# A change to a kernel

A Trainium2 kernel in Tile for eight cores. Each change is traced through the code before it is run; then its result is given, and at the end why.

## The inputs

From the reference program:

~~~python
kernel_name = 'mk_prb_d1_jaxref_r4_d8c6cd'
~~~

The reference program's inputs, by name, type and shape, before any split over the cores:

~~~text
L0_attn_x: bfloat16 [8, 1024, 256]
L0_attn_in_proj_w: bfloat16 [1160, 256]
L0_attn_conv_w: bfloat16 [640, 4]
L0_attn_conv_b: bfloat16 [640]
L0_attn_dt_bias: bfloat16 [8]
L0_attn_lambda_base: bfloat16 [8, 32]
L0_attn_theta_base: bfloat16 [8, 32]
L0_attn_theta_w1: bfloat16 [256, 48]
L0_attn_theta_w2: bfloat16 [48, 256]
L0_attn_viscosity_eta: bfloat16 [8, 32]
L0_attn_D: bfloat16 [8]
L0_attn_norm_w: bfloat16 [512]
L0_attn_out_proj_w: bfloat16 [256, 512]
L0_ffn_router_w: bfloat16 [256, 8]
L0_ffn_router_b: bfloat16 [8]
L0_ffn_expert_w: bfloat16 [8, 256, 256]
L0_ffn_expert_b: bfloat16 [8, 256]
~~~

## The kernel

This version passes the check below.

~~~python
from contextlib import ExitStack
import concourse.tile as tile
from concourse import mybir
BF = mybir.dt.bfloat16
F32 = mybir.dt.float32
ACT = mybir.ActivationFunctionType
ALU = mybir.AluOpType
AX = mybir.AxisListType
PI = 3.14159265
TWO_PI = 6.283185
INV_2PI = 1.0 / 6.283185307179586
MAGIC = 12582912.0
LIM = 85.0
CORES = ("core_a", "core_b", "hbm")
def input_shard_spec():
    return {"L0_attn_x": (CORES, None, None)}
def bc(ap, axis, n):
    u = ap.unsqueeze(axis)
    shape = list(u.shape)
    shape[axis] = n
    return u.to_broadcast(shape)
def kernel(tc, ins, outs):
    nc = tc.nc
    out = outs[0]
    V, S, G, T, Y = nc.vector, nc.scalar, nc.gpsimd, nc.tensor, nc.sync
    x_d = ins["L0_attn_x"]
    win_d = ins["L0_attn_in_proj_w"]
    cw_d = ins["L0_attn_conv_w"]
    cb_d = ins["L0_attn_conv_b"]
    with ExitStack() as es:
        cp = es.enter_context(tc.sbuf_pool(name="const", bufs=1))
        wpc = es.enter_context(tc.sbuf_pool(name="workc", bufs=2))
        mp = es.enter_context(tc.sbuf_pool(name="mid", bufs=1))
        xpool = es.enter_context(tc.sbuf_pool(name="xpool", bufs=2))
        es.enter_context(tc.manual_schedule())
        early = ExitStack()
        es.callback(early.close)
        ap_ = early.enter_context(tc.sbuf_pool(name="early", bufs=1))
        wpa = early.enter_context(tc.sbuf_pool(name="worka", bufs=2))
        pp = es.enter_context(tc.psum_pool(name="ps", bufs=8))
        dp = es.enter_context(tc.tile_pool(name="dram", bufs=1, space=tile.bass.MemoryType.DRAM))
        es.enter_context(nc.allow_non_contiguous_dma(reason="small parameter loads"))
        es.enter_context(nc.allow_low_precision(reason="bf16 operands"))
        def C(name, shape, dt=BF):
            return cp.tile(shape, dt, name=name)
        def M(name, shape, dt=BF, tag=None):
            return mp.tile(shape, dt, name=name, tag=tag or name)
        def A(name, shape, dt=BF, tag=None):
            return ap_.tile(shape, dt, name=name, tag=tag or name)
        def ps(shape, dt=F32):
            full = pp.tile([128, 512] if dt == F32 else [128, 1024], dt, name="psb", tag="psb")
            n = 1
            for s in shape[1:]:
                n *= s
            ap = full[: shape[0], :n]
            if len(shape) == 3:
                ap = ap.rearrange("p (a b) -> p a b", a=shape[1])
            elif len(shape) == 4:
                ap = ap.rearrange("p (a b c) -> p a b c", a=shape[1], b=shape[2])
            return ap
        x_sb = C("x_sb", [128, 8, 256])
        xv = x_d[0].rearrange("(n p) d -> p n d", p=128)
        xn = M("xn", [128, 8, 256], tag="xn_dg")
        xT = M("xT", [128, 2, 1024], tag="xin_xT")
        wzxT = M("wzxT", [128, 2, 1024])
        t1a = A("t1a", [49, 1024])
        wbk = A("wbk", [128, 4, 256], tag="wbk_bcs")
        wbT = A("wbT", [128, 2, 4, 128], tag="wbT_wo")
        wzx = A("wzx", [128, 8, 256])
        wdt = A("wdt", [8, 256])
        w1 = A("w1", [128, 2, 48])
        w2a = A("w2a", [49, 256])
        wbc = A("wbc", [128, 256])
        cwall = A("cwall", [128, 5, 4])
        etlb = A("etlb", [128, 2, 2])
        cbbc = A("cbbc", [128, 1])
        dtb = A("dtb", [128, 8])
        rw = A("rw", [128, 2, 8])
        rbb = A("rbb", [128, 8])
        db = A("db", [128, 8])
        cbx = M("cbx", [1, 512])
        nw = A("nw", [128, 4])
        ew = C("ew", [128, 2, 8, 256])
        eb = C("eb", [8, 256])
        ident = C("ident", [128, 128])
        ones = C("ones", [128, 128])
        negh = C("negh", [128, 8], F32)
        mask = C("mask", [128, 128])
        dmat = C("dmat", [128, 2, 2, 2, 128])
        ud = C("ud", [128, 2, 2, 2, 1024])
        S.preload_act_table_set("natural_log_exp_and_others")
        Y.dma_start(x_sb[:, 0:4], xv[:, 0:4])
        S.dma_start(x_sb[:, 4:8], xv[:, 4:8])
        Y.dma_start(wdt[:], win_d[1152:1160])
        S.dma_start(cwall[:], cw_d.rearrange("(c p) k -> p c k", p=128))
        Y.dma_start(wbc[:], win_d[1024:1152])
        Y.dma_start(w1[:], ins["L0_attn_theta_w1"].rearrange("(c p) e -> p c e", p=128))
        S.dma_start(rw[:], ins["L0_ffn_router_w"].rearrange("(c p) e -> p c e", p=128))
        Y.dma_start(w2a[:48], ins["L0_attn_theta_w2"][:, :])
        S.dma_start(w2a[48:49], ins["L0_attn_theta_base"].rearrange("h k -> (h k)").unsqueeze(0))
        S.dma_start(etlb[:, 0], ins["L0_attn_viscosity_eta"].rearrange("(c j) k -> (j k) c", j=4))
        S.dma_start(etlb[:, 1], ins["L0_attn_lambda_base"].rearrange("(c j) k -> (j k) c", j=4))
        Y.dma_start(wzx[:, 4:8], win_d[512:1024].rearrange("(c p) d -> p c d", p=128))
        Y.dma_start(cbx[:], cb_d[0:512].unsqueeze(0))
        Y.dma_start(wzx[:, 0:4], win_d[0:512].rearrange("(c p) d -> p c d", p=128))
        for kk in range(2):
            Y.dma_start(ew[:, kk], ins["L0_ffn_expert_w"][:, kk * 128 : kk * 128 + 128].rearrange("e p d -> p e d"))
        Y.dma_start(eb[:], ins["L0_ffn_expert_b"][:, :])
        Y.dma_start(nw[:], ins["L0_attn_norm_w"].rearrange("(c p) -> p c", p=128))
        G.memset(negh[:], -0.5)
        G.memset(ident[:], 1.0)
        G.affine_select(ident[:], ident[:], [[-1, 128]], ALU.is_equal, 0.0, base=0, channel_multiplier=1)
        G.dma_start(dtb[:], ins["L0_attn_dt_bias"][:].partition_broadcast(128))
        G.dma_start(rbb[:], ins["L0_ffn_router_b"][:].partition_broadcast(128))
        G.dma_start(db[:], ins["L0_attn_D"][:].partition_broadcast(128))
        for g in range(2):
            for r in range(2):
                q = g * 2 + r
                G.dma_start(cbbc[32 * q : 32 * q + 32], cb_d[512 + 64 * g : 576 + 64 * g].rearrange("(k r) -> k r", r=2)[:, r : r + 1])
        udf = ud[:].rearrange("p a b c t -> p (a b c t)")
        V.memset(ones[:], 1.0)
        one8 = A("one8", [128, 8], F32)
        V.memset(one8[:], 1.0)
        lim = A("lim", [128, 128])
        V.memset(lim[:], LIM)
        hpi = A("hpi", [128, 1], F32)
        V.memset(hpi[:], PI / 2)
        wei = A("wei", [128, 8], F32)
        xnT = C("xnT", [128, 2, 1028])
        V.memset(xnT[:, :, 0:4], 0.0)
        V.memset(udf[:, 0:4096].bitcast(F32), 0.0)
        id2 = A("id2", [128, 64])
        sel = A("sel", [128, 64, 32])
        st = A("st", [128, 8, 6], F32)
        mv = A("mv", [128, 8, 2], F32)
        rstd = A("rstd", [128, 8], F32)
        for hf in range(2):
            sl = slice(4 * hf, 4 * hf + 4)
            for n in range(4 * hf, 4 * hf + 4):
                V.bn_stats(st[:, n], x_sb[:, n])
            for n in range(4 * hf, 4 * hf + 4):
                V.bn_aggr(mv[:, n], st[:, n])
            V.tensor_scalar(rstd[:, sl], mv[:, sl, 1], 1e-5, None, ALU.add)
            G.tensor_tensor(rstd[:, sl], rstd[:, sl], negh[:, 0:4], ALU.pow)
            if hf == 0:
                G.iota(wei[:], [[-1, 8]], base=8, channel_multiplier=0, allow_small_or_imprecise_dtypes=True)
        pr = ps([128, 8, 8])
        pdd = ps([128, 8, 8])
        for hf in range(2):
            p0 = ps([128, 2, 512], BF)
            for kk in range(2):
                for n in range(4):
                    T.transpose(p0[:, kk, n * 128 : n * 128 + 128], x_sb[:, 4 * hf + n, kk * 128 : kk * 128 + 128], ident[:])
            S.copy(xT[:, :, 512 * hf : 512 * hf + 512], p0)
            for n in range(4 * hf, 4 * hf + 4):
                V.tensor_scalar(xn[:, n], x_sb[:, n], mv[:, n, 0:1], rstd[:, n : n + 1], ALU.subtract, ALU.mult)
            if hf == 0:
                V.tensor_tensor(id2[:], ident[:, 0:64], ident[:, 64:128], ALU.add)
        def wz_t(i):
            p = ps([128, 2, 512], BF)
            for kk in range(2):
                for c in range(4):
                    T.transpose(p[:, kk, c * 128 : c * 128 + 128], wzx[:, 4 * i + c, kk * 128 : kk * 128 + 128], ident[:])
            S.copy(wzxT[:, :, 512 * i : 512 * i + 512], p)
        wdtT = A("wdtT", [128, 2, 8])
        pw = ps([128, 2, 8], BF)
        for kk in range(2):
            T.transpose(pw[:, kk], wdt[:, kk * 128 : kk * 128 + 128], ident[:8, :8])
        V.tensor_copy(wdtT[:], pw)
        pcs = ps([128, 8])
        for kk in range(2):
            T.matmul(pcs, ones[:], rw[:, kk], start=kk == 0, stop=kk == 1)
        wz_t(1)
        for hf in range(2):
            p1 = ps([128, 2, 512], BF)
            for kk in range(2):
                for n in range(4):
                    T.transpose(p1[:, kk, n * 128 : n * 128 + 128], xn[:, 4 * hf + n, kk * 128 : kk * 128 + 128], ident[:])
            (S.copy if hf else V.tensor_copy)(xnT[:, :, 4 + 512 * hf : 516 + 512 * hf], p1)
            for n in range(4 * hf, 4 * hf + 4):
                for kk in range(2):
                    T.matmul(pr[:, n], xT[:, kk, n * 128 : n * 128 + 128], rw[:, kk], start=kk == 0, stop=kk == 1)
        wz_t(0)
        pt1 = []
        for hf in range(2):
            for n in range(4 * hf, 4 * hf + 4):
                for kk in range(2):
                    T.matmul(pdd[:, n], xnT[:, kk, 4 + n * 128 : 132 + n * 128], wdtT[:, kk], start=kk == 0, stop=kk == 1)
        for hf in range(2):
            p = ps([48, 512])
            for kk in range(2):
                T.matmul(p, w1[:, kk], xnT[:, kk, 4 + 512 * hf : 516 + 512 * hf], start=kk == 0, stop=kk == 1)
            pt1.append(p)
        G.tensor_copy(sel[:], bc(id2[:], 2, 32))
        G.memset(t1a[:], 1.0)
        G.memset(mask[:], 1.0)
        G.affine_select(mask[:], mask[:], [[1, 128]], ALU.is_ge, 0.0, base=0, channel_multiplier=-1)
        da = A("da", [128, 8, 8], F32)
        dab = A("dab", [128, 8, 8], F32)
        dt = A("dt", [128, 8, 8], F32)
        lg = A("lg", [128, 8, 8], F32)
        l2 = A("l2", [128, 8, 8], F32)
        l3 = A("l3", [128, 8, 8], F32)
        lm = A("lm", [128, 8], F32)
        gate = A("gate", [128, 8], F32)
        oh = A("oh", [128, 8, 8])
        cs = A("cs", [128, 8], F32)
        ohT = M("ohT", [8, 1024])
        ohd = dp.tile([8, 8, 128], BF, name="ohd")
        etl = A("etl", [128, 2, 2], F32)
        V.tensor_copy(etl[:], etlb[:])
        nwf = A("nwf", [128, 4], F32)
        V.tensor_copy(nwf[:], nw[:])
        V.tensor_copy(cs[:], pcs)
        V.tensor_tensor(l2[:], bc(cs[:], 1, 8), bc(mv[:, :, 0], 2, 8), ALU.mult)
        for k in range(4):
            V.tensor_scalar(wbk[:, k], wbc[:], cwall[:, 4, k : k + 1], None, ALU.mult)
        V.tensor_tensor(lg[:], pr, l2[:], ALU.subtract)
        V.tensor_tensor(lg[:], lg[:], bc(rstd[:], 2, 8), ALU.mult)
        V.tensor_tensor(da[:], pdd, bc(dtb[:], 1, 8), ALU.add)
        V.scalar_tensor_tensor(dab[:], da[:], -1.0, da[:], ALU.mult, ALU.max)
        V.tensor_tensor(lg[:], lg[:], bc(rbb[:], 1, 8), ALU.add)
        V.tensor_reduce(lm[:], lg[:], AX.X, ALU.max)
        S.activation(dab[:], dab[:], ACT.Exp, scale=-1.0)
        S.activation(dab[:], dab[:], ACT.Ln, bias=one8[:, 0:1])
        V.tensor_tensor(lg[:], lg[:], bc(lm[:], 2, 8), ALU.subtract)
        S.activation(l2[:], lg[:], ACT.Exp)
        S.preload_act_table_set("silu_and_others")
        for hf in range(2):
            S.activation(t1a[:48, 512 * hf : 512 * hf + 512], pt1[hf], ACT.Tanh)
        pwb = ps([128, 2, 4, 128], BF)
        for kk in range(2):
            for k in range(4):
                T.transpose(pwb[:, kk, k], wbk[:, k, kk * 128 : kk * 128 + 128], ident[:])
        V.scalar_tensor_tensor(dt[:], da[:], 0.0, dab[:], ALU.max, ALU.add)
        dhl = A("dhl", [128, 2, 64])
        dtf = dt[:].rearrange("p n h -> p (n h)")
        V.tensor_copy(dhl[:, 0], dtf)
        V.tensor_tensor(dhl[:, 1], dtf, dhl[:, 0], ALU.subtract)
        pdt = ps([128, 128], BF)
        T.transpose(pdt, dhl[:].rearrange("p a b -> p (a b)"), ident[:])
        dtT = A("dtT", [128, 128])
        V.scalar_tensor_tensor(l3[:], lg[:], 0.0, bc(wei[:], 1, 8), ALU.is_ge, ALU.mult)
        V.tensor_copy(dtT[:], pdt)
        V.tensor_reduce(lm[:], l3[:], AX.X, ALU.max)
        V.tensor_reduce(gate[:], l2[:], AX.X, ALU.add)
        V.tensor_tensor(l3[:], l3[:], bc(lm[:], 2, 8), ALU.is_equal)
        V.reciprocal(gate[:], gate[:])
        V.tensor_tensor(oh[:], l3[:], bc(gate[:], 2, 8), ALU.mult)
        def router2():
            poh = ps([8, 1024], BF)
            for n in range(8):
                T.transpose(poh[:, n * 128 : n * 128 + 128], oh[:, n], ident[:])
            V.tensor_copy(ohT[:], poh)
            Y.dma_start(ohd[:].rearrange("n e t -> e n t"), ohT[:].rearrange("e (n t) -> e n t", n=8))
        eu = M("eu", [128, 2, 1024])
        ev = M("ev", [128, 2, 1024])
        co = M("co", [128, 2, 1024])
        si = M("si", [128, 2, 1024])
        ldt = M("ldt", [128, 2, 1024], F32)
        plast = A("plast", [128, 2], F32)
        FD = C("FD", [128, 2, 8], F32)
        class Th:
            pass
        def theta_pe(hf):
            ths = [Th(), Th()]
            sl = slice(512 * hf, 512 * hf + 512)
            for h in range(2):
                th = ths[h]
                q = ps([128, 4, 128])
                for n in range(4):
                    i = 8 * (4 * hf + n) + 4 * h
                    T.matmul(q[:, n], sel[:, i : i + 4].rearrange("p j k -> p (j k)"), dtT[:], start=True, stop=True)
                th.q = q.rearrange("p n t -> p (n t)")
                th.p = ps([128, 512])
                T.matmul(th.p, w2a[:, h * 128 : h * 128 + 128], t1a[:, sl], start=True, stop=True)
            return ths
        def theta_a(hf, ths):
            sl = slice(512 * hf, 512 * hf + 512)
            for h in range(2):
                th = ths[h]
                th.dtr = mp.tile([128, 512], F32, name="dtr", tag="dtr", bufs=4)
                th.thc = wpa.tile([128, 512], F32, name="thc", tag="thc", bufs=3)
                th.thd = wpa.tile([128, 512], F32, name="thd", tag="thd", bufs=3)
                th.ph = th.thc
                S.copy(th.dtr[:], th.q)
                V.tensor_scalar(th.thc[:], th.p, PI / 2, -PI / 2, ALU.min, ALU.max)
                S.activation(ldt[:, h, sl], th.thc[:], ACT.Square)
                G.tensor_scalar(ldt[:, h, sl], ldt[:, h, sl], etl[:, 0, h : h + 1], etl[:, 1, h : h + 1], ALU.mult, ALU.add)
                G.tensor_tensor(ldt[:, h, sl], ldt[:, h, sl], th.dtr[:], ALU.mult)
                V.scalar_tensor_tensor(th.thd[:], th.thc[:], INV_2PI, th.q, ALU.mult, ALU.mult)
            for h in range(2):
                th = ths[h]
                init = 0.0 if hf == 0 else plast[:, h : h + 1]
                V.tensor_tensor_scan(th.ph[:], bc(one8[:, 0], 1, 512), th.thd[:], init, ALU.mult, ALU.add)
                if hf == 0:
                    V.tensor_copy(plast[:, h : h + 1], th.ph[:, 511:512])
                V.tensor_scalar(th.thd[:], th.ph[:], MAGIC, MAGIC, ALU.add, ALU.subtract)
                G.tensor_tensor(th.ph[:], th.ph[:], th.thd[:], ALU.subtract)
            for h in range(2):
                for n in range(4):
                    tl = slice(512 * hf + 128 * n, 512 * hf + 128 * n + 128)
                    V.tensor_tensor_scan(ldt[:, h, tl], ldt[:, h, tl], lim[:], 0.0, ALU.add, ALU.min)
            return ths
        def theta_sin(hf, ths):
            sl = slice(512 * hf, 512 * hf + 512)
            for h in range(2):
                th = ths[h]
                S.activation(si[:, h, sl], th.ph[:], ACT.Sin, scale=TWO_PI)
                S.activation(th.thd[:], th.ph[:], ACT.Abs)
                S.activation(co[:, h, sl], th.thd[:], ACT.Sin, scale=-TWO_PI, bias=hpi[:])
        def theta_exp(hf, ths):
            sl = slice(512 * hf, 512 * hf + 512)
            S.activation(eu[:, :, sl], ldt[:, :, sl], ACT.Exp, scale=-1.0)
            S.activation(ev[:, :, sl], ldt[:, :, sl], ACT.Exp)
            a, b = (1, 5) if hf == 0 else (5, 8)
            S.activation(FD[:, :, a:b], ldt[:].rearrange("p h (n t) -> p h n t", t=128)[:, :, a - 1 : b - 1, 127], ACT.Exp, scale=-1.0)
            for h in range(2):
                G.tensor_tensor(ev[:, h, sl], ev[:, h, sl], ths[h].dtr[:], ALU.mult)
        bcs = A("bcs", [128, 1024], tag="wbk_bcs")
        bcd = dp.tile([2, 4, 32, 512], BF, name="bcd")
        rep = M("rep", [128, 4, 1024])
        def bcproj(hf):
            sl = slice(512 * hf, 512 * hf + 512)
            p = ps([128, 512])
            for i, (k, kk) in enumerate([(k, kk) for k in range(4) for kk in range(2)]):
                T.matmul(p, wbT[:, kk, k], xnT[:, kk, 1 + k + 512 * hf : 513 + k + 512 * hf], start=i == 0, stop=i == 7)
            S.activation(bcs[:, sl], p, ACT.Silu, bias=cbbc[:])
            Y.dma_start(bcd[hf].rearrange("q k t -> (q k) t"), bcs[:, sl])
            for j in range(4):
                Y.dma_start(rep[32 * j : 32 * j + 32, :, sl], bcd[hf].rearrange("q k t -> k q t"))
        vv = C("vv", [128, 2, 2, 1024])
        uu = C("uu", [128, 2, 2, 1024])
        def uv(hf, g):
            sl = slice(512 * hf, 512 * hf + 512)
            def W(nm):
                return mp.tile([128, 2, 512], BF, name=nm, tag=nm, bufs=1)
            def rp(q):
                return bc(rep[:, q, sl], 1, 2)
            e, tr = (ev, "es") if g else (eu, "es")
            es_ = W(tr)
            ec = e[:, :, sl]
            V.tensor_tensor(es_[:], ec, si[:, :, sl], ALU.mult)
            yield
            V.tensor_tensor(ec, ec, co[:, :, sl], ALU.mult)
            yield
            es_ = es_[:]
            Br, Bi, Cr, Ci = rp(0), rp(1), rp(2), rp(3)
            if g == 0:
                todo = ((uu[:, 0], Cr, ec, Ci, es_, ALU.subtract), (uu[:, 1], Cr, es_, Ci, ec, ALU.add))
            else:
                todo = ((vv[:, 0], Br, ec, Bi, es_, ALU.add), (vv[:, 1], Br, es_, Bi, ec, ALU.subtract))
            for dst, a, b, c, d, op in todo:
                ta, tb = W("ta"), W("tb")
                V.tensor_tensor(ta[:], b, a, ALU.mult)
                yield
                V.tensor_tensor(tb[:], d, c, ALU.mult)
                yield
                V.tensor_tensor(dst[:, :, sl], ta[:], tb[:], op)
                yield
            if g == 0:
                for j in range(4):
                    Y.dma_start(ud[32 * j : 32 * j + 32, :, :, j % 2, sl].rearrange("p a b t -> p (a b) t"), uu[32 * j : 32 * j + 32, :, :, sl].rearrange("p a b t -> p (a b) t"))
        zs = C("zs", [128, 4, 1024])
        xs = C("xs", [128, 8, 512])
        def proj(i, hf, c):
            p = ps([128, 512])
            for kk in range(2):
                T.matmul(p, wzxT[:, kk, i * 512 + c * 128 : i * 512 + c * 128 + 128], xnT[:, kk, 4 + 512 * hf : 516 + 512 * hf], start=kk == 0, stop=kk == 1)
            return p
        def xproj(hf):
            for c in range(4):
                S.copy(xin[:, c, 4 + 512 * hf : 516 + 512 * hf], proj(1, hf, c))
        def zproj(hf, cs_=range(4)):
            for c in cs_:
                S.activation(zs[:, c, 512 * hf : 512 * hf + 512], proj(0, hf, c), ACT.Silu)
        def conv(n):
            p = ps([128, 512])
            T.matmul(p, ones[0:1, :], cbx[:], start=True, stop=False, skip_group_check=True)
            for c in range(4):
                for k in range(4):
                    T.matmul(p[:, c * 128 : c * 128 + 128], xin[:, c, 1 + k + n * 128 : 129 + k + n * 128], dg[:, c, k], start=False, stop=c == 3 and k == 3, skip_group_check=True)
            S.activation(xs[:, n], p, ACT.Silu)
        t0 = C("t0", [128, 8, 256], F32)
        ohbs = {}
        def ohb_load(m):
            o = xpool.tile([128, 2, 8, 128], BF, name="ohb", tag="ohb")
            Y.dma_start(o[:].rearrange("p n e t -> p (n e t)"), ohd[2 * m : 2 * m + 2].rearrange("n e t -> (n e t)").partition_broadcast(128))
            ohbs[2 * m], ohbs[2 * m + 1] = o[:, 0], o[:, 1]
        def moe_xe(n, E):
            xe = xpool.tile([128, 2, 8, 128], BF, name="xe", tag="xe")
            for kk in range(2):
                E.tensor_tensor(xe[:, kk], bc(xnT[:, kk, 4 + n * 128 : 132 + n * 128], 1, 8), ohbs[n], ALU.mult)
            return xe
        def moe_mm(n, xe):
            pm = ps([128, 256])
            T.matmul(pm, ident[:], x_sb[:, n], start=True, stop=False)
            T.matmul(pm, ohT[:, n * 128 : n * 128 + 128], eb[:], start=False, stop=False)
            for e in range(8):
                for kk in range(2):
                    T.matmul(pm, xe[:, kk, e], ew[:, kk, e], start=False, stop=e == 7 and kk == 1)
            S.copy(t0[:, n], pm)
        woT = C("woT", [128, 4, 256])
        dg = M("dg", [128, 4, 4, 128], tag="xn_dg")
        xin = M("xin", [128, 4, 1028], tag="xin_xT")
        G.memset(xin[:, :, 0:4], 0.0)
        G.tensor_tensor(dg[:].rearrange("p c k t -> p (c k) t"), bc(ident[:], 1, 16), bc(cwall[:, 0:4].rearrange("p c k -> p (c k)"), 2, 128), ALU.mult)
        Sbd = []
        for i in range(2):
            sb = C("Sbd%d" % i, [128, 2, 2, 128])
            G.memset(sb[:].rearrange("p a b c -> p (a b c)").bitcast(F32), 0.0)
            Sbd.append(sb)
        G.memset(udf[:, 4096:8192].bitcast(F32), 0.0)
        for kk in range(2):
            S.copy(
                wbT[:, kk].rearrange("p t (g r k) -> p (t g) r k", g=2, r=2),
                pwb[:, kk].rearrange("p t (g k r) -> p (t g) r k", g=2, r=2),
            )
        th0 = theta_pe(0)
        theta_a(0, th0)
        router2()
        bcproj(0)
        th1 = theta_pe(1)
        for j in range(2):
            for h in range(2):
                G.tensor_tensor(dmat[:, j, h], bc(ident[:], 1, 2), bc(db[:, 4 * h + 2 * j : 4 * h + 2 * j + 2], 2, 128), ALU.mult)
        ohb_load(0)
        ohb_load(1)
        theta_sin(0, th0)
        theta_a(1, th1)
        theta_exp(0, th0)
        xproj(0)
        xproj(1)
        S.preload_act_table_set("silu_and_others")
        bcproj(1)
        wo = A("wo", [128, 2, 512], tag="wbT_wo")
        Y.dma_start(wo[:], ins["L0_attn_out_proj_w"].rearrange("(c p) e -> p c e", p=128))
        for _ in uv(0, 0):
            pass
        xes = {}
        xes[0] = moe_xe(0, G)
        conv(0)
        conv(1)
        theta_sin(1, th1)
        conv(2)
        conv(3)
        zproj(0)
        xes[1] = moe_xe(1, G)
        ohb_load(2)
        moe_mm(0, xes[0])
        theta_exp(1, th1)
        S.preload_act_table_set("silu_and_others")
        conv(4)
        for _ in uv(0, 1):
            pass
        p = ps([128, 4, 256], BF)
        for c in range(4):
            for dd in range(2):
                T.transpose(p[:, c, dd * 128 : dd * 128 + 128], wo[:, dd, c * 128 : c * 128 + 128], ident[:])
        for c in range(4):
            S.activation(woT[:, c], p[:, c], ACT.Copy, scale=nwf[:, c : c + 1])
        def uv1():
            for g in range(2):
                yield from uv(1, g)
        filler = uv1()
        def fill(k):
            for _ in range(k):
                next(filler, None)
        early.close()
        lp = es.enter_context(tc.sbuf_pool(name="late", bufs=1, reuse_waits="tile"))
        S32 = C("S32", [128, 2, 2, 64], F32)
        every = lp.tile([128, 8, 8, 256], BF, name="every")
        mine = C("mine", [128, 8, 256])
        wp = wpc
        def m_mm(n):
            tsl = slice(n * 128, n * 128 + 128)
            pj = [ps([128, 2, 256]) for _ in range(2)]
            for j in range(2):
                T.matmul(pj[j].rearrange("p a b -> p (a b)"), ident[:], dmat[:, j].rearrange("p h a t -> p (h a t)"), start=True, stop=False, skip_group_check=True)
            for h in range(2):
                for ri in range(2):
                    for j in range(2):
                        rs = slice(64 * j, 64 * j + 64)
                        T.matmul(pj[j][:, h], vv[rs, ri, h, tsl], ud[rs, ri, h, :, tsl], start=False, stop=h == 1 and ri == 1, tile_position=(64 * j, 0), skip_group_check=True)
            return pj
        def m_ev(pj):
            ms = wp.tile([128, 8, 128], BF, name="ms", tag="ms")
            for j in range(2):
                V.tensor_tensor(ms[:, 4 * j : 4 * j + 4], pj[j].rearrange("p h (a t) -> p (h a) t", a=2), bc(mask[:], 1, 4), ALU.mult)
            return ms
        def y_mm(n, ms):
            tsl = slice(n * 128, n * 128 + 128)
            py = [ps([128, 2, 128]) for _ in range(2)]
            for j in range(2):
                for h in range(2):
                    for i in range(2):
                        hd = 4 * h + 2 * j + i
                        T.matmul(py[j][64 * i : 64 * i + 64, h], xs[:, n, hd * 64 : hd * 64 + 64], ms[:, 4 * j + 2 * h + i], start=h == 0, stop=n == 0 and h == 1, skip_group_check=True)
            if n:
                for h in range(2):
                    for ri in range(2):
                        for j in range(2):
                            rs = slice(64 * j, 64 * j + 64)
                            T.matmul(py[j][:, h], Sbd[n % 2][rs, ri, h], uu[rs, ri, h, tsl], start=False, stop=h == 1 and ri == 1, tile_position=(64 * j, 0), skip_group_check=True)
            return py
        def v_t(n):
            tsl = slice(n * 128, n * 128 + 128)
            pv = ps([128, 4, 128], BF)
            for ri in range(2):
                for h in range(2):
                    T.transpose(pv[:, ri * 2 + h], vv[:, ri, h, tsl], ident[:])
            vT = wp.tile([128, 4, 128], BF, name="vT", tag="vT")
            S.copy(vT[:], pv)
            return vT
        def s_mm(n, vT):
            pd = ps([128, 2, 2, 64])
            for ri in range(2):
                for h in range(2):
                    for j in range(4):
                        hd = 4 * h + j
                        T.matmul(pd[32 * j : 32 * j + 32, ri, h], vT[:, ri * 2 + h, 32 * j : 32 * j + 32], xs[:, n, hd * 64 : hd * 64 + 64], start=True, stop=True, tile_position=(0, 32 * j))
            return pd
        def s_up(n, pd):
            if n == 0:
                V.tensor_copy(S32[:], pd)
            else:
                for h in range(2):
                    V.scalar_tensor_tensor(S32[:, :, h], S32[:, :, h], FD[:, h, n : n + 1], pd[:, :, h], ALU.mult, ALU.add)
            Fb = bc(bc(FD[:, :, n + 1], 1, 2), 3, 64)
            Sb = wp.tile([128, 2, 2, 64], BF, name="Sb", tag="Sb")
            G.tensor_tensor(Sb[:], S32[:], Fb, ALU.mult)
            for j in range(4):
                d = Sbd[(n + 1) % 2][32 * j : 32 * j + 32, :, :, 64 * (j % 2) : 64 * (j % 2) + 64]
                if j < 2:
                    G.tensor_copy(d, Sb[32 * j : 32 * j + 32])
                else:
                    S.copy(d, Sb[32 * j : 32 * j + 32])
        def g_ev(n, py):
            tsl = slice(n * 128, n * 128 + 128)
            g = wp.tile([128, 4, 128], BF, name="g", tag="g")
            for j in range(2):
                V.tensor_tensor(g[:, j::2], py[j], zs[:, j::2, tsl], ALU.mult)
            g2 = wp.tile([128, 4, 128], BF, name="g2", tag="g2", bufs=1)
            S.activation(g2[:], g[:], ACT.Square)
            return g, g2
        def o_mm(g, g2):
            po = ps([128, 257])
            for c in range(4):
                T.matmul(po[:, 256:257], g2[:, c], ones[:, 0:1], start=c == 0, stop=c == 3)
            for c in range(4):
                T.matmul(po[:, 0:256], g[:, c], woT[:, c], start=c == 0, stop=c == 3)
            return po
        def rg_(po):
            rg = wp.tile([128, 1], F32, name="rg", tag="rg")
            V.tensor_scalar(rg[:], po[:, 256:257], 1.0 / 512, 1e-5, ALU.mult, ALU.add)
            G.tensor_tensor(rg[:], rg[:], negh[:, 0:1], ALU.pow)
            return rg
        vT = v_t(0)
        pj = m_mm(0)
        pd = s_mm(0, vT)
        ms = m_ev(pj)
        xes[2] = moe_xe(2, G)
        fill(4)
        pend = None
        with tc.collective(replica_groups=[list(range(8))], shared_outs=[every[:]], sems=8) as cc:
            def finish(n, po, rg):
                V.scalar_tensor_tensor(mine[:, n], po[:, 0:256], rg[:], t0[:, n], ALU.mult, ALU.add)
                inc = cc.remote_dma_broadcast_einops(every[:, n], mine[:, n], remote_sem=cc.sems[n], repeat="R p f -> S p R f")
                cc.wait_inc(cc.sems[n], inc, acquire=[every[:, n]])
            def store(n):
                Y.dma_start(out[:, n * 128 : n * 128 + 128].rearrange("r p d -> p r d"), every[:, n])
            extra = {0: ("m1",), 1: ("c5", "m2"), 2: ("z0", "c6", "m3"), 3: ("z1", "c7", "m4"), 4: ("m5",), 5: ("m6",), 6: ("m7",)}
            fills = {0: 4, 1: 4, 2: 4}
            for n in range(8):
                if n < 7:
                    s_up(n, pd)
                if n < 6:
                    vT = v_t(n + 1)
                if pend:
                    po = o_mm(*pend)
                    rg = rg_(po)
                py = y_mm(n, ms)
                if n < 7:
                    pj = m_mm(n + 1)
                g, g2 = g_ev(n, py)
                if n < 6:
                    pd = s_mm(n + 1, vT)
                for t in extra.get(n, ()):
                    k = int(t[1])
                    if t[0] == "m":
                        moe_mm(k, xes[k])
                        if k == 1:
                            xes[3] = moe_xe(3, G)
                            ohb_load(3)
                    elif t[0] == "c":
                        conv(k)
                    else:
                        zproj(1, (2 * k, 2 * k + 1))
                if n < 7:
                    ms = m_ev(pj)
                if pend:
                    finish(n - 1, po, rg)
                if n > 1:
                    store(n - 2)
                pend = (g, g2)
                fill(fills.get(n, 0))
                if 0 < n < 5:
                    xes[n + 3] = moe_xe(n + 3, V)
            po = o_mm(*pend)
            rg = rg_(po)
            finish(7, po, rg)
            store(6)
            store(7)
~~~

## The check

Each version is built for the chip and then run in the instruction-level simulator with its race detector on. The run must end, and the outputs must be finite and agree with the reference within bounds. A version can fail by a data race, a semaphore race, a deadlock, NaN or inf, wrong values, a read of memory that it has not written, or a refusal by the build. The simulator fills memory that was never written with NaN and refuses most reads of bytes that still belong to an earlier tile. Tile gives a tile its slot at its first write; tiles of one tag take their slots in the order in which the code first writes them, while other ready work may be reordered; a deadlock over slots is found when the kernel is built.

## Change 1, to the kernel above

~~~diff
--- before.py
+++ after.py
@@ -11,6 +11,7 @@
 INV_2PI = 1.0 / 6.283185307179586
 MAGIC = 12582912.0
 LIM = 85.0
+OHB = 4
 CORES = ("core_a", "core_b", "hbm")
 def input_shard_spec():
     return {"L0_attn_x": (CORES, None, None)}
@@ -87,7 +88,6 @@
         negh = C("negh", [128, 8], F32)
         mask = C("mask", [128, 128])
         dmat = C("dmat", [128, 2, 2, 2, 128])
-        ud = C("ud", [128, 2, 2, 2, 1024])
         S.preload_act_table_set("natural_log_exp_and_others")
         Y.dma_start(x_sb[:, 0:4], xv[:, 0:4])
         S.dma_start(x_sb[:, 4:8], xv[:, 4:8])
@@ -102,11 +102,13 @@
         S.dma_start(etlb[:, 1], ins["L0_attn_lambda_base"].rearrange("(c j) k -> (j k) c", j=4))
         Y.dma_start(wzx[:, 4:8], win_d[512:1024].rearrange("(c p) d -> p c d", p=128))
         Y.dma_start(cbx[:], cb_d[0:512].unsqueeze(0))
+        wo = A("wo", [128, 2, 512])
+        Y.dma_start(nw[:], ins["L0_attn_norm_w"].rearrange("(c p) -> p c", p=128))
+        Y.dma_start(wo[:], ins["L0_attn_out_proj_w"].rearrange("(c p) e -> p c e", p=128))
         Y.dma_start(wzx[:, 0:4], win_d[0:512].rearrange("(c p) d -> p c d", p=128))
         for kk in range(2):
             Y.dma_start(ew[:, kk], ins["L0_ffn_expert_w"][:, kk * 128 : kk * 128 + 128].rearrange("e p d -> p e d"))
         Y.dma_start(eb[:], ins["L0_ffn_expert_b"][:, :])
-        Y.dma_start(nw[:], ins["L0_attn_norm_w"].rearrange("(c p) -> p c", p=128))
         G.memset(negh[:], -0.5)
         G.memset(ident[:], 1.0)
         G.affine_select(ident[:], ident[:], [[-1, 128]], ALU.is_equal, 0.0, base=0, channel_multiplier=1)
@@ -117,7 +119,6 @@
             for r in range(2):
                 q = g * 2 + r
                 G.dma_start(cbbc[32 * q : 32 * q + 32], cb_d[512 + 64 * g : 576 + 64 * g].rearrange("(k r) -> k r", r=2)[:, r : r + 1])
-        udf = ud[:].rearrange("p a b c t -> p (a b c t)")
         V.memset(ones[:], 1.0)
         one8 = A("one8", [128, 8], F32)
         V.memset(one8[:], 1.0)
@@ -128,7 +129,6 @@
         wei = A("wei", [128, 8], F32)
         xnT = C("xnT", [128, 2, 1028])
         V.memset(xnT[:, :, 0:4], 0.0)
-        V.memset(udf[:, 0:4096].bitcast(F32), 0.0)
         id2 = A("id2", [128, 64])
         sel = A("sel", [128, 64, 32])
         st = A("st", [128, 8, 6], F32)
@@ -210,7 +210,6 @@
         etl = A("etl", [128, 2, 2], F32)
         V.tensor_copy(etl[:], etlb[:])
         nwf = A("nwf", [128, 4], F32)
-        V.tensor_copy(nwf[:], nw[:])
         V.tensor_copy(cs[:], pcs)
         V.tensor_tensor(l2[:], bc(cs[:], 1, 8), bc(mv[:, :, 0], 2, 8), ALU.mult)
         for k in range(4):
@@ -247,6 +246,7 @@
         V.tensor_tensor(l3[:], l3[:], bc(lm[:], 2, 8), ALU.is_equal)
         V.reciprocal(gate[:], gate[:])
         V.tensor_tensor(oh[:], l3[:], bc(gate[:], 2, 8), ALU.mult)
+        V.tensor_copy(nwf[:], nw[:])
         def router2():
             poh = ps([8, 1024], BF)
             for n in range(8):
@@ -358,9 +358,6 @@
                 yield
                 V.tensor_tensor(dst[:, :, sl], ta[:], tb[:], op)
                 yield
-            if g == 0:
-                for j in range(4):
-                    Y.dma_start(ud[32 * j : 32 * j + 32, :, :, j % 2, sl].rearrange("p a b t -> p (a b) t"), uu[32 * j : 32 * j + 32, :, :, sl].rearrange("p a b t -> p (a b) t"))
         zs = C("zs", [128, 4, 1024])
         xs = C("xs", [128, 8, 512])
         def proj(i, hf, c):
@@ -384,15 +381,16 @@
         t0 = C("t0", [128, 8, 256], F32)
         ohbs = {}
         def ohb_load(m):
-            o = xpool.tile([128, 2, 8, 128], BF, name="ohb", tag="ohb")
+            o = xpool.tile([128, 2, 8, 128], BF, name="ohb", tag="ohb", bufs=2)
             Y.dma_start(o[:].rearrange("p n e t -> p (n e t)"), ohd[2 * m : 2 * m + 2].rearrange("n e t -> (n e t)").partition_broadcast(128))
             ohbs[2 * m], ohbs[2 * m + 1] = o[:, 0], o[:, 1]
-        def moe_xe(n, E):
-            xe = xpool.tile([128, 2, 8, 128], BF, name="xe", tag="xe")
-            for kk in range(2):
-                E.tensor_tensor(xe[:, kk], bc(xnT[:, kk, 4 + n * 128 : 132 + n * 128], 1, 8), ohbs[n], ALU.mult)
-            return xe
-        def moe_mm(n, xe):
+        xes = {}
+        def moe_xe(n, kk, E):
+            if kk == 0:
+                xes[n] = xpool.tile([128, 2, 8, 128], BF, name="xe", tag="xe", bufs=3)
+            E.tensor_tensor(xes[n][:, kk], bc(xnT[:, kk, 4 + n * 128 : 132 + n * 128], 1, 8), ohbs[n], ALU.mult)
+        def moe_mm(n):
+            xe = xes[n]
             pm = ps([128, 256])
             T.matmul(pm, ident[:], x_sb[:, n], start=True, stop=False)
             T.matmul(pm, ohT[:, n * 128 : n * 128 + 128], eb[:], start=False, stop=False)
@@ -410,7 +408,6 @@
             sb = C("Sbd%d" % i, [128, 2, 2, 128])
             G.memset(sb[:].rearrange("p a b c -> p (a b c)").bitcast(F32), 0.0)
             Sbd.append(sb)
-        G.memset(udf[:, 4096:8192].bitcast(F32), 0.0)
         for kk in range(2):
             S.copy(
                 wbT[:, kk].rearrange("p t (g r k) -> p (t g) r k", g=2, r=2),
@@ -419,46 +416,42 @@
         th0 = theta_pe(0)
         theta_a(0, th0)
         router2()
-        bcproj(0)
-        th1 = theta_pe(1)
-        for j in range(2):
-            for h in range(2):
-                G.tensor_tensor(dmat[:, j, h], bc(ident[:], 1, 2), bc(db[:, 4 * h + 2 * j : 4 * h + 2 * j + 2], 2, 128), ALU.mult)
-        ohb_load(0)
-        ohb_load(1)
-        theta_sin(0, th0)
-        theta_a(1, th1)
-        theta_exp(0, th0)
-        xproj(0)
-        xproj(1)
-        S.preload_act_table_set("silu_and_others")
-        bcproj(1)
-        wo = A("wo", [128, 2, 512], tag="wbT_wo")
-        Y.dma_start(wo[:], ins["L0_attn_out_proj_w"].rearrange("(c p) e -> p c e", p=128))
-        for _ in uv(0, 0):
-            pass
-        xes = {}
-        xes[0] = moe_xe(0, G)
-        conv(0)
-        conv(1)
-        theta_sin(1, th1)
-        conv(2)
-        conv(3)
-        zproj(0)
-        xes[1] = moe_xe(1, G)
-        ohb_load(2)
-        moe_mm(0, xes[0])
-        theta_exp(1, th1)
-        S.preload_act_table_set("silu_and_others")
-        conv(4)
-        for _ in uv(0, 1):
-            pass
         p = ps([128, 4, 256], BF)
         for c in range(4):
             for dd in range(2):
                 T.transpose(p[:, c, dd * 128 : dd * 128 + 128], wo[:, dd, c * 128 : c * 128 + 128], ident[:])
         for c in range(4):
             S.activation(woT[:, c], p[:, c], ACT.Copy, scale=nwf[:, c : c + 1])
+        bcproj(0)
+        th1 = theta_pe(1)
+        dbv = db[:].rearrange("p (h j b) -> p b j h", h=2, j=2)
+        for b in range(2):
+            for jj in range(2):
+                G.tensor_tensor(dmat[:, b, jj], bc(ident[:], 1, 2), bc(dbv[:, b, jj], 2, 128), ALU.mult)
+        for m in range(4):
+            ohb_load(m)
+        theta_sin(0, th0)
+        theta_a(1, th1)
+        xproj(0)
+        xproj(1)
+        theta_exp(0, th0)
+        theta_exp(1, th1)
+        S.preload_act_table_set("silu_and_others")
+        for k in range(3):
+            for kk in range(2):
+                moe_xe(k, kk, G)
+        bcproj(1)
+        for _ in uv(0, 0):
+            pass
+        for k in range(4):
+            conv(k)
+        theta_sin(1, th1)
+        zproj(0)
+        for k in range(4, 8):
+            conv(k)
+        moe_mm(0)
+        for _ in uv(0, 1):
+            pass
         def uv1():
             for g in range(2):
                 yield from uv(1, g)
@@ -474,19 +467,21 @@
         wp = wpc
         def m_mm(n):
             tsl = slice(n * 128, n * 128 + 128)
-            pj = [ps([128, 2, 256]) for _ in range(2)]
-            for j in range(2):
-                T.matmul(pj[j].rearrange("p a b -> p (a b)"), ident[:], dmat[:, j].rearrange("p h a t -> p (h a t)"), start=True, stop=False, skip_group_check=True)
-            for h in range(2):
-                for ri in range(2):
-                    for j in range(2):
-                        rs = slice(64 * j, 64 * j + 64)
-                        T.matmul(pj[j][:, h], vv[rs, ri, h, tsl], ud[rs, ri, h, :, tsl], start=False, stop=h == 1 and ri == 1, tile_position=(64 * j, 0), skip_group_check=True)
+            pj = [ps([128, 4, 128]) for _ in range(2)]
+            for jj in range(2):
+                for b in range(2):
+                    T.matmul(pj[b][:, 2 * jj : 2 * jj + 2], ident[:], dmat[:, b, jj], start=jj == 0, stop=False, skip_group_check=True)
+                for h in range(2):
+                    for ri in range(2):
+                        for b in range(2):
+                            r0 = 32 * (2 * jj + b)
+                            rs = slice(r0, r0 + 32)
+                            T.matmul(pj[b][:, 2 * jj + h], vv[rs, ri, h, tsl], uu[rs, ri, h, tsl], start=False, stop=jj == 1 and h == 1 and ri == 1, tile_position=(r0, 0), skip_group_check=True)
             return pj
         def m_ev(pj):
-            ms = wp.tile([128, 8, 128], BF, name="ms", tag="ms")
-            for j in range(2):
-                V.tensor_tensor(ms[:, 4 * j : 4 * j + 4], pj[j].rearrange("p h (a t) -> p (h a) t", a=2), bc(mask[:], 1, 4), ALU.mult)
+            ms = wp.tile([128, 2, 4, 128], BF, name="ms", tag="ms")
+            for b in range(2):
+                V.tensor_tensor(ms[:, b], pj[b], bc(mask[:], 1, 4), ALU.mult)
             return ms
         def y_mm(n, ms):
             tsl = slice(n * 128, n * 128 + 128)
@@ -495,7 +490,7 @@
                 for h in range(2):
                     for i in range(2):
                         hd = 4 * h + 2 * j + i
-                        T.matmul(py[j][64 * i : 64 * i + 64, h], xs[:, n, hd * 64 : hd * 64 + 64], ms[:, 4 * j + 2 * h + i], start=h == 0, stop=n == 0 and h == 1, skip_group_check=True)
+                        T.matmul(py[j][64 * i : 64 * i + 64, h], xs[:, n, hd * 64 : hd * 64 + 64], ms[:, i, 2 * j + h], start=h == 0, stop=n == 0 and h == 1, skip_group_check=True)
             if n:
                 for h in range(2):
                     for ri in range(2):
@@ -526,21 +521,16 @@
             else:
                 for h in range(2):
                     V.scalar_tensor_tensor(S32[:, :, h], S32[:, :, h], FD[:, h, n : n + 1], pd[:, :, h], ALU.mult, ALU.add)
-            Fb = bc(bc(FD[:, :, n + 1], 1, 2), 3, 64)
-            Sb = wp.tile([128, 2, 2, 64], BF, name="Sb", tag="Sb")
-            G.tensor_tensor(Sb[:], S32[:], Fb, ALU.mult)
             for j in range(4):
-                d = Sbd[(n + 1) % 2][32 * j : 32 * j + 32, :, :, 64 * (j % 2) : 64 * (j % 2) + 64]
-                if j < 2:
-                    G.tensor_copy(d, Sb[32 * j : 32 * j + 32])
-                else:
-                    S.copy(d, Sb[32 * j : 32 * j + 32])
+                rs = slice(32 * j, 32 * j + 32)
+                d = Sbd[(n + 1) % 2][rs, :, :, 64 * (j % 2) : 64 * (j % 2) + 64]
+                G.tensor_tensor(d, S32[rs], bc(bc(FD[rs, :, n + 1], 1, 2), 3, 64), ALU.mult)
         def g_ev(n, py):
             tsl = slice(n * 128, n * 128 + 128)
             g = wp.tile([128, 4, 128], BF, name="g", tag="g")
             for j in range(2):
                 V.tensor_tensor(g[:, j::2], py[j], zs[:, j::2, tsl], ALU.mult)
-            g2 = wp.tile([128, 4, 128], BF, name="g2", tag="g2", bufs=1)
+            g2 = wp.tile([128, 4, 128], BF, name="g2", tag="g2")
             S.activation(g2[:], g[:], ACT.Square)
             return g, g2
         def o_mm(g, g2):
@@ -555,12 +545,13 @@
             V.tensor_scalar(rg[:], po[:, 256:257], 1.0 / 512, 1e-5, ALU.mult, ALU.add)
             G.tensor_tensor(rg[:], rg[:], negh[:, 0:1], ALU.pow)
             return rg
+        fill(2)
         vT = v_t(0)
         pj = m_mm(0)
         pd = s_mm(0, vT)
         ms = m_ev(pj)
-        xes[2] = moe_xe(2, G)
-        fill(4)
+        s_up(0, pd)
+        fill(2)
         pend = None
         with tc.collective(replica_groups=[list(range(8))], shared_outs=[every[:]], sems=8) as cc:
             def finish(n, po, rg):
@@ -569,43 +560,37 @@
                 cc.wait_inc(cc.sems[n], inc, acquire=[every[:, n]])
             def store(n):
                 Y.dma_start(out[:, n * 128 : n * 128 + 128].rearrange("r p d -> p r d"), every[:, n])
-            extra = {0: ("m1",), 1: ("c5", "m2"), 2: ("z0", "c6", "m3"), 3: ("z1", "c7", "m4"), 4: ("m5",), 5: ("m6",), 6: ("m7",)}
+            xe_g = {0: ((3, 0),), 1: ((3, 1),), 2: ((4, 0),), 3: ((5, 0),), 4: ((6, 0),), 5: ((7, 0),)}
+            xe_v = {2: ((4, 1),), 3: ((5, 1),), 4: ((6, 1),), 5: ((7, 1),)}
             fills = {0: 4, 1: 4, 2: 4}
             for n in range(8):
+                py = y_mm(n, ms)
                 if n < 7:
-                    s_up(n, pd)
+                    pj = m_mm(n + 1)
                 if n < 6:
                     vT = v_t(n + 1)
                 if pend:
                     po = o_mm(*pend)
                     rg = rg_(po)
-                py = y_mm(n, ms)
+                g, g2 = g_ev(n, py)
                 if n < 7:
-                    pj = m_mm(n + 1)
-                g, g2 = g_ev(n, py)
+                    moe_mm(n + 1)
+                    ms = m_ev(pj)
                 if n < 6:
                     pd = s_mm(n + 1, vT)
-                for t in extra.get(n, ()):
-                    k = int(t[1])
-                    if t[0] == "m":
-                        moe_mm(k, xes[k])
-                        if k == 1:
-                            xes[3] = moe_xe(3, G)
-                            ohb_load(3)
-                    elif t[0] == "c":
-                        conv(k)
-                    else:
-                        zproj(1, (2 * k, 2 * k + 1))
-                if n < 7:
-                    ms = m_ev(pj)
+                    s_up(n + 1, pd)
+                if n < 4:
+                    zproj(1, (n,))
+                for k in xe_g.get(n, ()):
+                    moe_xe(*k, G)
                 if pend:
                     finish(n - 1, po, rg)
                 if n > 1:
                     store(n - 2)
                 pend = (g, g2)
                 fill(fills.get(n, 0))
-                if 0 < n < 5:
-                    xes[n + 3] = moe_xe(n + 3, V)
+                for k in xe_v.get(n, ()):
+                    moe_xe(*k, V)
             po = o_mm(*pend)
             rg = rg_(po)
             finish(7, po, rg)
~~~

### Trace

1. Hunks in order.
 - A constant `OHB = 4` is added.
 - `ud`, its memsets and its copy DMAs go.
 - `wo` becomes its own early tile, loaded at the start; the `nw` load and the `nwf` copy move.
 - `ohb` gets `bufs=2` and `xe` gets `bufs=3`. `moe_xe` takes a `kk`; `moe_mm` looks up `xes`.
 - The middle section is reordered: `woT` is made early, `for m in range(4): ohb_load(m)` precedes `bcproj(1)`, and convs and exps are regrouped.
 - `m_mm` uses 32-row tiles with `uu`; `dmat`, `ms` and `y_mm` are re-indexed.
 - `s_up` writes `Sbd` directly on gpsimd; `g2` loses `bufs=1`.
 - The loop runs `s_up` one trip ahead, and fills and `moe_xe` are re-dealt.

2. Head indices. `pj[b][:, 2 * jj + h]` takes rows 32*(2jj+b). In `vv` and `uu`, partition group j of half h belongs to head 4h+j, so the block holds head 4h+2jj+b. `y_mm` wants hd = 4h+2j+i and reads `ms[:, i, 2 * j + h]`, which is the block with b=i, jj=j. For hd=7 (h=1, j=1, i=1) that is `ms[:, 1, 3]`, made from rows 96..127 at h=1. `dbv` orders as "p b j h", so `dmat[:, b, jj]` carries D for 4h+2jj+b, h=0,1. The indices agree.

3. Could the accumulation bits go wrong in `pj`? At jj=0 the identity matmul has `start=jj == 0`, which clears the whole bank and writes blocks 0,1. At jj=1 the identity has start False on blocks 2,3, whose bits are clear, so it overwrites; the row matmuls then add. The Trainium skill's PSUM page states that overwrite-where-clear rule. The output covers all 128 partitions, so no quadrant is left out.

4. Do two row tiles meet in one bank? The PSUM page warns that different row tiles writing one bank may collide. In `pj[0]` rows 0..31 write at jj=0 and rows 64..95 at jj=1. Between them come the two identity matmuls, which use all 128 rows and so occupy every row group. Within one jj, b=0 and b=1 write separate banks. No two small row tiles follow each other into one bank.

5. `Sbd` rotation. `s_up(0)` writes `Sbd[1]` before the loop; trip 0 reads none. Trip 0's `s_up(1)` writes `Sbd[0]`, and trip 1's `y_mm` reads `Sbd[1]`. Trip n writes `Sbd[n % 2]` after `y_mm(n)` has read it. The last call is `s_up(6)` at n=5, reading `FD[:, :, 7]`, which `theta_exp(1)` wrote (a,b = 5,8). The gpsimd operands are SBUF only, with equal partitions `rs`. Off-diagonal zeros still come from the memsets.

6. `xe` slots (3). Tiles 0,1,2 fill before the loop. Tile 3 at n=0 needs `moe_mm(0)`, which precedes the loop. Tile 4 at n=2 needs `moe_mm(1)` from n=0. Tile 7 at n=5 needs `moe_mm(4)` from n=3. Each second half precedes its `moe_mm`. PSUM in a trip: py 2, pj 2, pv 1, po 1, then moe and pd; py is released by `g_ev`, so eight banks serve.

7. `ohb` slots. `OHB` is used nowhere; the line says `tag="ohb", bufs=2`. Loads 0 and 1 take both slots. Load 2 needs slot 0 free, that is `moe_xe(0, *)` and `moe_xe(1, *)` finished. Load 3 needs slot 1 free, that is `moe_xe(2, *)` and `moe_xe(3, *)` finished, since `ohbs[2]` and `ohbs[3]` belong to load 1. In the earlier text `ohb_load(2)` came after `moe_xe(1, G)` and `ohb_load(3)` after `moe_xe(3, G)`; now all four come before any `moe_xe`.

8. Does load 2 alone stop anything? It waits on gpsimd's `moe_xe` 0 and 1, in `for k in range(3)`, which need load 0, `xnT` and free xe slots. Gpsimd's earlier work there (`dmat`, `theta_a(1)`, `theta_exp` products) needs nothing from the sync queue after load 2. In engine order this load gets through.

9. Load 3. `moe_xe(3, 0)` is in `xe_g[0]` and `moe_xe(3, 1)` in `xe_g[1]`, trips 0 and 1. Under `tc.manual_schedule()`, taken as keeping each queue in written order, the sync queue stands at load 3 until trip 1's gpsimd work is done. Behind it on that queue are `bcproj(1)`'s `Y.dma_start(bcd[hf]...)` and the four `rep[...]` loads for hf=1.

10. Who needs `rep` for hf=1? The filler `uv(1, 0)`. `fill(2)` before `v_t(0)` runs its two `es_`/`ec` products, which do not touch `rep`. `fill(2)` after `s_up(0, pd)` runs `ta` = b*a with `Cr = rp(2)` and `tb` with `Ci = rp(3)`, both on slice 512:1024. The vector engine, strict FIFO, stops at `ta` until the `rep` loads land.

11. Can gpsimd reach `moe_xe(3, *)` without vector? After `s_up(0)` its next compute is trip 0's `s_up(1, pd)`: `G.tensor_tensor(d, S32[rs], ...)`. That reads `S32` updated by `V.scalar_tensor_tensor`, queued on vector behind the blocked `ta`. `moe_xe(3, 0)` is written after `s_up(n + 1, pd)`, so gpsimd stops first. `moe_xe(3, 1)` is a trip later still.

12. The ring: load 3 on sync waits for gpsimd's `moe_xe(3, *)`; gpsimd waits for vector's `S32` of step 1; vector waits for `rep` hf=1; those loads stand behind load 3 on sync. No timing breaks it. It breaks only if the build moves the later DMAs ahead of load 3, which the printed lines do not show; the text of `manual_schedule` is left out.

13. Remaining places. `woT` reads `wo` and `nwf`, both written earlier under those names. `zproj(1, (n,))` fills c=0..3 by n=3, before `g_ev(4)` reads that half. `theta_sin(0)` still precedes `theta_a(1)`, so the slot for the fourth `thc` tile is released first. Removing `ud` frees 16 KiB per partition against 2 KiB for `wo`, 4 KiB for a third `xe` and 1 KiB for a second `g2`, so space shrinks.

14. Weighing. The arithmetic, bits and rotations hold. The one fault met is the two-slot `ohb` with four loads issued ahead of their readers, closing a cycle through sync, gpsimd and vector. The forecast is a deadlock over slots, probably reported by the build; the doubt is whether ready DMAs may overtake load 3.

Verdict before the run: it deadlocks (chance of passing: 14 in 100).

### Result

The version deadlocked.

~~~text
concourse.bass_interp.DeadlockException: Deadlock detected!
Tile ohb_530 (needed by I-531, InstDMACopy from kernel.py::385) is waiting for a slot of tag 'ohb' (without tag= or offset=, a tile's tag is its name) of pool 'xpool' (bufs=2); all of that tag's slots are held by ohb_526, ohb_528.
If the tiles on a line above must be live at the same time, raise bufs= for their tag or give some of them another tag.
Core 0, ins I-632, InstDMACopy from kernel.py::329 deadlocked waiting for instruction I-531, InstDMACopy from kernel.py::385 to start in instruction I-632
Core 0, ins I-633, InstDMACopy from kernel.py::331 deadlocked waiting for instruction I-632, InstDMACopy from kernel.py::329 to complete in instruction I-633
Core 0, ins I-634, InstDMACopy from kernel.py::331 deadlocked waiting for instruction I-632, InstDMACopy from kernel.py::329 to complete in instruction I-634
Core 0, ins I-634, InstDMACopy from kernel.py::331 deadlocked waiting for instruction I-633, InstDMACopy from kernel.py::331 to start in instruction I-634
Core 0, ins I-635, InstDMACopy from kernel.py::331 deadlocked waiting for instruction I-634, InstDMACopy from kernel.py::331 to start in instruction I-635
Core 0, ins I-858, BassTilePoolBoundary (release boundary of pool early) from kernel.py::462 deadlocked waiting for instruction I-632, InstDMACopy from kernel.py::329 to complete in instruction I-858
Core 0, ins I-858, BassTilePoolBoundary (release boundary of pool early) from kernel.py::462 deadl
~~~

## Trying a fix

Steps 9 to 12 found it. I-531 is likely load 3: I-632, `bcproj(1)`'s store, waits for its start. `ohb_526` and `ohb_528` are likely loads 1 and 2. One repair gives slots to all four loads; `OHB = 4`, never used, supplies them and keeps the early loads.

~~~diff
--- before.py
+++ after.py
@@ -382,5 +382,5 @@
         ohbs = {}
         def ohb_load(m):
-            o = xpool.tile([128, 2, 8, 128], BF, name="ohb", tag="ohb", bufs=2)
+            o = xpool.tile([128, 2, 8, 128], BF, name="ohb", tag="ohb", bufs=OHB)
             Y.dma_start(o[:].rearrange("p n e t -> p (n e t)"), ohd[2 * m : 2 * m + 2].rearrange("n e t -> (n e t)").partition_broadcast(128))
             ohbs[2 * m], ohbs[2 * m + 1] = o[:, 0], o[:, 1]
~~~

Four slots let every `ohb` load start without a reader, so the sync queue reaches the `rep` loads and vector and gpsimd proceed. Two more slots cost 8 KiB per partition; with `wo`, the third `xe` and the second `g2` that is 15 KiB, against 16 KiB from `ud` and 1 KiB from `Sb`. The remaining risk is a second fault in the reordered loop or in the 32-row tiles of `m_mm`, which the deadlock kept from being checked; the trace found none. Chance of passing: 87 in 100.

The patched version failed with a data race.

~~~text
concourse.bass_interp.WorkerRaceCondition: Worker process crashed during simulation: 1 (exit code 1), 2 (exit code 1), 3 (exit code 1), 4 (exit code 1), 5 (exit code 1), 6 (exit code 1), 7 (exit code 1), 8 (exit code 1)
Worker 1 raised bass_rust.PsumBankConflict: PSUM bank conflict (core 0): PE WRITE(psb_875) and the earlier PE WRITE(psb_875) both use PSUM bank 2, partitions 0-31, and nothing orders them: the earlier instruction is PE instruction #680 and engine PE is only synchronized with PE instructions through #482. PSUM collision: two Tensor Engine matmuls from different row tiles (stationary operands at SBUF partitions 0 and 64, tiling mode 32x128) write the same PSUM bank quadrant (partitions 0-127 and 0-127) without ordering. The PE array runs different row tiles of one tiling mode concurrently; on tr [cut]
[cut]
~~~

### A second try, on top of the first

The deadlock is gone; a PSUM fault that it hid shows. The printed part of the cut message names two PE writes of `psb_875`, bank 2, from row tiles at partitions 0 and 64 in mode 32x128. In `m_mm`, `r0 = 32 * (2 * jj + b)` gives `pj[0]` rows 0 and 64, and `pj[1]` rows 32 and 96. The identity matmuls between them bring no order that the detector counts: PE is synchronized only through #482, and the earlier write is #680. So step 4's ordering does not hold for the detector. The Trainium skill's PSUM page says that different row tiles may not write one bank at the same time. Each row tile needs its own bank: four tiles, each started by its identity matmul, keep the 32-row tiles and the direct use of `uu`. `m_ev` must read all four.

~~~diff
--- before.py
+++ after.py
@@ -468,8 +468,8 @@
         def m_mm(n):
             tsl = slice(n * 128, n * 128 + 128)
-            pj = [ps([128, 4, 128]) for _ in range(2)]
+            pj = [[ps([128, 2, 128]) for _ in range(2)] for _ in range(2)]
             for jj in range(2):
                 for b in range(2):
-                    T.matmul(pj[b][:, 2 * jj : 2 * jj + 2], ident[:], dmat[:, b, jj], start=jj == 0, stop=False, skip_group_check=True)
+                    T.matmul(pj[jj][b], ident[:], dmat[:, b, jj], start=True, stop=False, skip_group_check=True)
                 for h in range(2):
                     for ri in range(2):
@@ -477,10 +477,11 @@
                             r0 = 32 * (2 * jj + b)
                             rs = slice(r0, r0 + 32)
-                            T.matmul(pj[b][:, 2 * jj + h], vv[rs, ri, h, tsl], uu[rs, ri, h, tsl], start=False, stop=jj == 1 and h == 1 and ri == 1, tile_position=(r0, 0), skip_group_check=True)
+                            T.matmul(pj[jj][b][:, h], vv[rs, ri, h, tsl], uu[rs, ri, h, tsl], start=False, stop=h == 1 and ri == 1, tile_position=(r0, 0), skip_group_check=True)
             return pj
         def m_ev(pj):
             ms = wp.tile([128, 2, 4, 128], BF, name="ms", tag="ms")
             for b in range(2):
-                V.tensor_tensor(ms[:, b], pj[b], bc(mask[:], 1, 4), ALU.mult)
+                for jj in range(2):
+                    V.tensor_tensor(ms[:, b, 2 * jj : 2 * jj + 2], pj[jj][b], bc(mask[:], 1, 2), ALU.mult)
             return ms
         def y_mm(n, ms):
~~~

Each bank now receives small matmuls from one row tile only, and a later tile in it waits for vector's read. The new risk is the bank count: two `py`, four `pj`, one `pv` and one `po` make eight. The next, `pm`, can take a bank that `g_ev` or the copy to `vT` releases, and neither needs `pm`; `m_ev` frees four more before `s_up`. No bank ring appears, so what is left is a fault not yet reached. Chance of passing: 84 in 100.

The patched version passed the check.

The run confirms that four slots and one bank per row tile pass the check together; the four-bank hunk ran only with the first try's patch, and neither ran on a chip. Both faults are cured, and the change is kept. The price is 8 KiB per partition, two more banks for `m_mm` and four vector products in `m_ev` instead of two. "Each row tile needs its own bank" is too strong: a wait between the two writes would also order them. Which load each `ohb` name stands for was inferred.

## Why change 1 failed

Two rules decide the case. The first is that in this kernel a load waiting for a slot holds the DMAs written after it on its queue, stores and loads alike; the message's waits for a start show this. Before the change, `ohb_load(2)` stood after `bcproj(1)` and `moe_xe(1, G)`, and `ohb_load(3)` after `moe_xe(3, G)`, so the `rep` copies were never behind a load whose slot needed them.

The second is that two row tiles of one tiling mode run concurrently and may write one bank quadrant only with real ordering between them. It comes from the second message and from the Trainium skill's PSUM page. A matmul over all rows, written between them, gives no order that the detector counts. Before the change, `m_mm` used two 64-row tiles, and each wrote its own `pj[j]`. The deadlock hid this fault, since the simulator's bank check comes after the build.

On a chip. The build stops while the instructions are being ordered, so no program exists and nothing reaches a chip.

The trace in hindsight. The forecast of a deadlock was right. Steps 9 to 11 close a ring by the code; of them the message prints only the part in step 9, the `bcproj(1)` DMAs held behind an `ohb` load. Step 12 lists one ring through sync, gpsimd and vector; the message prints a further edge, the pool boundary at `early.close()`, which the trace did not look for. Step 9 rested on a guess about `tc.manual_schedule()`. The printed start waits bear it out for these DMAs, and step 14's doubt about overtaking goes with it. Whether the vector ring appears in the message cannot be seen.

Step 4 is false. It took the two identity matmuls, because they use all rows, as enough to part rows 0..31 from rows 64..95 in `pj[0]`; the second run refused exactly that pair of row tiles. Step 14's "The one fault met" therefore left a second fault standing.

To carry over. When slot-limited loads are moved earlier on an in-order DMA queue, count the slots and find the last reader of each tile to be displaced. Then check that nothing queued behind the waiting load, including what a pool's release boundary waits for, is needed before that reader. When a matmul is split into smaller row tiles, list the row tiles that write each bank quadrant. Where there are two or more of one tiling mode, give each its own bank or put a real wait or an explicit drain between them; program order is neither.
